# A change to a kernel

A Trainium2 kernel in raw Bass. Each change is traced through the code before it is run; then its result is given, and at the end why.

## The inputs

The reference program's inputs, by name, type and shape:

~~~text
x: float32 [4, 512, 512]
ctx_1024: float32 [4, 512, 256]
mask_BxS2_bf1: bool [4, 512]
L0_xattn_Wq: float32 [128, 256]
L0_xattn_bq: float32 [128]
L0_xattn_Wk: float32 [128, 256]
L0_xattn_bk: float32 [128]
L0_ffn_gate_w: float32 [8, 512]
L0_ffn_expert_fc1: float32 [8, 352, 512]
L0_ffn_expert_fc2: float32 [8, 352, 512]
L0_ffn_expert_proj: float32 [8, 512, 352]
L0_ffn_shared_fc1: float32 [1408, 512]
L0_ffn_shared_fc2: float32 [1408, 512]
L0_ffn_shared_proj: float32 [512, 1408]
L0_ffn_shared_gate_w: float32 [1, 512]
L1_xattn_Wq: float32 [512, 2048]
L1_xattn_Wk: float32 [256, 1024]
L1_xattn_Wv: float32 [256, 1024]
L1_xattn_Wo: float32 [2048, 512]
L1_ffn_SU_ug: float32 [512]
L1_ffn_SU_dp: float32 [2048]
L1_ffn_Wscale_ug: float32 [4096]
L1_ffn_Wscale_dp: float32 [512]
L1_ffn_W_up: float32 [2048, 512]
L1_ffn_W_gate: float32 [2048, 512]
L1_ffn_W_down: float32 [512, 2048]
~~~

## The kernel

This version passes the check below. Parts that the changes do not touch are left out, as marked.

~~~python
from contextlib import ExitStack
import numpy as np
import concourse.bass as bass
from concourse import mybir
F32 = mybir.dt.float32
F32R = mybir.dt.float32r
U8 = mybir.dt.uint8
I32 = mybir.dt.int32
ALU = mybir.AluOpType
ACT = mybir.ActivationFunctionType
AX = mybir.AxisListType
P = 128
B, S, C = 4, 512, 512
CV = 256
TOK = B * S
NT = TOK // P
TT = S // P
# ... lines 18 to 20 left out
E, F_MOE, F_SHARED = 8, 352, 1408
# ... lines 22 to 28 left out
SUBS = SLOTS // P
# ... lines 30 to 44 left out
        self.n, self.bank = n, bank
# ... lines 46 to 52 left out
def ln_buffers(sb, sem, xn):
    R = Bag()
    R.xTh, R.xTl = sb("xT_hi", [P, KC, TOK], F32R), sb("xT_lo", [P, KC, TOK], F32R)
    R.stats = sb("ln_stats", [P, NT, 6], F32)
    R.mv = sb("ln_mean_var", [P, NT, 2], F32)
    R.veps = sb("ln_var_eps", [P, NT], F32)
    R.rstd = sb("ln_rstd", [P, NT], F32)
    R.mhalf = sb("ln_minus_half", [P, TT], F32)
    R.xn = xn
    R.chain = sem("ln_chain")
    R.stats_done = sem("ln_stats_done")
    R.pool_chain = sem("ln_pool_chain")
    R.rstd_ready = sem("ln_rstd_ready")
    R.xn_ready = sem("ln_xn_ready")
    R.xn_turned = sem("ln_xn_turned")
    R.hi_ready = sem("ln_hi_ready")
    R.xT_ready = sem("ln_xT_ready")
    return R
def ln_gpsimd(pool, R, shift=None):
    ch = Chain(pool, R.pool_chain)
    ch.link(pool.memset(R.mhalf[:], -0.5))
    def rstd(b):
# ... lines 75 to 78 left out
        if shift is not None:
# ... lines 80 to 84 left out
def ln_vector(dve, R, x, dst, bank, stored=None):
# ... lines 86 to 89 left out
    def norm(t):
# ... lines 91 to 94 left out
        if t >= len(R.xn):
            dve.wait_ge(R.xn_turned, t - len(R.xn) + 1)
            if stored is not None:
# ... lines 98 to 100 left out
    def low(t):
        dve.wait_ge(R.hi_ready, t + 1)
        hi, lo = dst(t)
        dve.tensor_tensor(lo, bank(t)[:].rearrange("p (k n) -> p k n", k=KC), f32(hi),
                          ALU.subtract).then_inc(R.xT_ready, 1)
    return stats, norm, low
def ln_tensor(pe, R, ident, bank):
# ... lines 108 to 118 left out
def program(nc, io):
# ... lines 120 to 125 left out
    with ExitStack() as top:
        x = top.enter_context(nc.sbuf_tensor("x", [P, NT, C], F32))
        ident = top.enter_context(nc.sbuf_tensor("ident", [P, P], F32))
# ... lines 129 to 133 left out
        with ExitStack() as moe:
            sb, _, _ = scope(nc, moe, "route")
# ... lines 136 to 139 left out
            gated_ffn(nc, io, G, "moe", weights=io["shared_w"], down=None, NG=3, GC=4, LAST=3)
# ... lines 141 to 144 left out
        gated_ffn(nc, io, G, "ffn", weights=io["ffn_w"], down=fold_dram, NG=4, GC=4, LAST=4)
# ... lines 146 to 155 left out
def channel_attention(nc, io, G):
    WD_LAG = 2
    with ExitStack() as ctx:
        sb, ps, sem = scope(nc, ctx, "ca")
        first_sem = sem("first")
        R = ln_buffers(sb, sem, xn=[sb(f"xn{i}", [P, C], F32) for i in range(2)])
# ... lines 162 to 189 left out
        M = Bag()
        M.ident_loaded = sem("ident_loaded")
        M.small_loaded = sem("small_loaded")
        M.const_loaded = sem("const_loaded")
        M.w_hi = sem("w_hi")
        M.w_ready = sem("w_ready")
        M.ctx_hi = sem("ctx_hi")
        M.ctx_ready = sem("ctx_ready")
        M.had_ready = sem("had_ready")
        M.qk_done = sem("qk_done")
        M.qk_hi = sem("qk_hi")
        M.qk_ready = sem("qk_ready")
        M.s_done = sem("s_done")
        M.max_ready = sem("max_ready")
        M.exp_done = sem("exp_done")
        M.norm_ready = sem("norm_ready")
        M.a_turned = sem("a_turned")
        M.a_hi = sem("a_hi")
        M.a_ready = sem("a_ready")
        M.x_done = sem("x_done")
        M.x_added = sem("x_added")
        M.chain = sem("chain")
        M.wd_scaled = sem("wd_scaled")
        M.wd_hi = sem("wd_hi")
        M.wd_ready = sem("wd_ready")
        M.wd_done = sem("wd_done")
        M.wd_out = sem("wd_out")
# ... lines 217 to 219 left out
        with nc.Block() as block:
# ... lines 221 to 346 left out
            def _(dve):
                ch = Chain(dve, M.chain)
                stats, norm, low = ln_vector(dve, R, x, xT_tile(R), lambda t: psT)
# ... lines 350 to 390 left out
                for i in range(NT):
# ... lines 392 to 403 left out
                    low(i)
# ... lines 405 to 409 left out
            def _(pe):
                turn_x = ln_tensor(pe, R, ident, lambda t: psT)
# ... lines 412 to 442 left out
                    pe.matmul(psW[:], hadr[:], wdl[n % 2][:], start=False, stop=True).then_inc(M.wd_done, 1)
                def weighted(t):
                    b = t // TT
                    if t % TT == 0:
                        pe.wait_ge(M.a_ready, t + TT)
                    pe.wait_ge(R.xT_ready, t + 1)
                    if t >= 1:
                        pe.wait_ge(M.x_added, t)
                    tok = slice(t * P, (t + 1) * P)
                    for k in range(KC):
                        last = product(pe, psX[:], (R.xTh[:, k, tok], R.xTl[:, k, tok]),
                                       (Ah[b % 2][:, k, :], Al[b % 2][:, k, :]), k == 0, k == KC - 1)
                    last.then_inc(M.x_done, 1)
                pe.wait_ge(M.w_ready, 1)
                qk(0)
                scores(0)
                scores(1)
                pe.wait_ge(M.ident_loaded, 16)
                for i in range(NT + TT):
                    b, tt = divmod(i, TT)
                    if i < NT:
                        turn(i)
                        if i >= 1:
                            pe.wait_ge(R.xT_ready, i)
                        turn_x(i)
                        if i + 2 < NT:
                            scores(i + 2)
                    if 0 <= i - WD_LAG < NF:
                        wd(i - WD_LAG)
                    if i >= TT:
                        weighted(i - TT)
                    if tt == 0 and b + 1 < B:
                        qk(b + 1)
def gated_ffn(nc, io, G, name, weights, down, NG, GC, LAST):
    moe = name == "moe"
    XN = 4 if moe else 2
    STEPS = B * GC
    COUNT_STEP = 7
    LINKS = 2
    with ExitStack() as ctx:
        sb, ps, sem = scope(nc, ctx, name)
        x, ident = G.x, G.ident
        raw = [sb(f"w_raw{j}", [P, WSLICE], F32) for j in range(GC)]
        whi = [sb(f"w_hi{j}", [P, WSLICE], F32R) for j in range(GC)]
        wlo = [sb(f"w_lo{j}", [P, WSLICE], F32R) for j in range(GC)]
        act_out = [sb(f"silu{i}", [P, S], F32) for i in range(2)]
        hhi = [sb(f"hidden_hi{i}", [P, S], F32R) for i in range(2)]
        hlo = [sb(f"hidden_lo{i}", [P, S], F32R) for i in range(2)]
        psG = [ps(f"ps_gate{i}") for i in range(2)]
        psU = [ps(f"ps_up{i}") for i in range(2)]
# ... lines 493 to 499 stand in the diff
        M.gate_done = sem("gate_done")
        M.up_done = sem("up_done")
        M.silu_done = sem("silu_done")
        M.hidden_steps = sem("hidden_steps")
        M.hidden_ready = sem("hidden_ready")
        M.hidden_free = sem("hidden_free")
        M.y_added = sem("y_added")
        M.const_loaded = sem("const_loaded")
        M.stored = sem("stored")
        M.prep = sem("prep")
        M.prep_pool = sem("prep_pool")
        M.prep_pe = sem("prep_pe")
        M.prep_act = sem("prep_act")
        M.normed = sem("normed")
        M.flown = sem("flown")
        M.rot_done = sem("rot_done")
        M.rot_hi = sem("rot_hi")
        M.rot_ready = sem("rot_ready")
        M.fold_loaded = sem("fold_loaded")
        M.fold_stored = sem("fold_stored")
        M.now_ready = sem("now_ready")
        raw_loaded = [sem(f"raw_loaded{j}") for j in range(GC)]
        raw_parts = 1 if down is None else 2
        if moe:
            gr = sb("router", [P, KC, RG], F32)
            grh, grl = sb("router_hi", [P, KC, RG], F32R), sb("router_lo", [P, KC, RG], F32R)
            consts = sb("route_consts", [P, E * E + E + TILES], F32)
            lower = consts[:, 0:E * E].rearrange("p (a b) -> p a b", a=E)
            fills = consts[:, E * E:E * E + E]
            tiles = consts[:, E * E + E:]
            sums = sb("sums", [P, 2, P], F32)
            sums_r = sb("sums_r", [P, 2, P], F32R)
            lg = sb("logits", [P, NT, RG], F32)
            pr = sb("probs", [P, NT, E], F32)
            sc1 = sb("row_scratch", [P, NT], F32)
            sig = sb("shared_gate", [P, NT], F32)
            beats = sb("beats", [P, NT // 4, E, E], F32)
            ties = sb("ties", [P, NT // 4, E, E], F32)
            rank = sb("rank", [P, NT, E], F32)
            first = [sb(f"is_entry{k}", [P, NT, E], F32) for k in range(2)]
            chosen = sb("chosen", [P, NT, E], F32R)
            slot = sb("slot", [P, NT, E], F32)
            scr = sb("route_scratch", [P, NT, E], F32)
            load = sb("expert_load", [P, E], F32)
            ntile = sb("expert_tiles", [P, E], F32)
            start = sb("expert_start", [P, E], F32)
            end = sb("expert_end", [P, E], F32)
            ge = sb("tile_past", [P, TILES, E], F32)
            te = sb("tile_expert_f", [P, TILES], F32)
            posf = [sb(f"slot_f{k}", [P, NT], F32) for k in range(2)]
            low7 = sb("slot_low", [P, NT], I32)
            high = sb("slot_high", [P, NT], I32)
            place = [sb(f"table_place{k}", [P, NT], I32) for k in range(2)]
            ids = sb("token_ids", [P, NT], I32)
            nothing = sb("zeros", [P, TILES * SUBS], I32)
            xn_stored = [sem(f"xn_stored{i}") for i in range(XN)]
            M.routed = sem("routed")
            M.counted = sem("counted")
            M.route_chain = sem("route_chain")
            M.places_ready = sem("places_ready")
            M.fill_ready = sem("fill_ready")
            M.table_filled = sem("table_filled")
            M.scattered = sem("scattered")
            M.table_loaded = sem("table_loaded")
            FOLD = 32
            fold = [sb(f"fold{i}", [P, NF, FOLD], F32) for i in range(2)]
        else:
            had = sb("h128", [P, P], F32)
            hadr = sb("h128_r", [P, P], F32R)
            half_turned = sb("butterfly", [P, C], F32)
            shift = sb("ln_shift", [P, NT], F32)
            su_ug = sb("su_ug", [P, C], F32)
            tabs = sb("tables", [P, 3, NF], F32)
            scales = sb("scales", [P, 2, NF], F32)
            now = sb("scales_now", [P, 2, GC], F32)
            uTh, uTl = sb("uT_hi", [P, KC, S], F32R), sb("uT_lo", [P, KC, S], F32R)
        def u_tile(t):
            tt = t % TT
# ... lines 578 to 592 stand in the diff
            if NG == 3:
                body(1, GC, "middle")
            else:
                with eng.Fori(1, NG - 1) as g:
                    body(g, GC, "middle")
            body(NG - 1, LAST, "last")
        with nc.Block() as block:
            @block.sync
            def _(sp):
                if moe:
                    sp.dma_start(gr[:], io["router"]).then_inc(M.const_loaded, 16)
                    sp.dma_start(consts[:], io["route_consts"].partition_broadcast(P)).then_inc(M.const_loaded, 16)
                    sp.dma_start(sums[:], io["sums"]).then_inc(M.const_loaded, 16)
                else:
                    sp.dma_start(had[:], io["h128"]).then_inc(M.const_loaded, 16)
                    sp.dma_start(su_ug[:], io["su_ug"].partition_broadcast(P)).then_inc(M.const_loaded, 16)
                    sp.dma_start(tabs[:], io["ffn_tables"]).then_inc(M.const_loaded, 16)
                def load_chunk(g, j):
                    if down is None:
                        sp.dma_start(raw[j][:], weights[g * GC + j]).then_inc(raw_loaded[j], 16)
                    else:
                        sp.dma_start(raw[j][:, 0:2 * C], weights[g * GC + j]).then_inc(raw_loaded[j], 16)
                        sp.dma_start(raw[j][:, 2 * C:], down[g * GC + j]).then_inc(raw_loaded[j], 16)
                for j in range(GC):
                    load_chunk(0, j)
                if moe:
                    for t in range(NT):
                        sp.wait_ge(R.xn_ready, t + 1)
                        sp.dma_start(G.xn_dram[t * P:(t + 1) * P, :], xn[t % XN][:]).then_inc(xn_stored[t % XN], 16)
                def refill(g, gc):
                    for j in range(gc):
                        sp.wait_ge(M.w_ready, ((g - 1) * GC + j + 1) * 3)
                        load_chunk(g, j)
                if NG == 3:
                    refill(1, GC)
                else:
                    with sp.Fori(1, NG - 1) as g:
                        refill(g, GC)
                refill(NG - 1, LAST)
                if moe:
                    for i in range(XN):
                        sp.wait_ge(xn_stored[i], 16 * (NT // XN))
                if not moe:
                    for t in range(NT):
                        sp.wait_ge(M.y_added, NT * (NG - 1) + t + 2)
                        sp.dma_start(io["out"][t // TT, (t % TT) * P:(t % TT + 1) * P, :], x[:, t, :]).then_inc(M.stored, 16)
                    sp.wait_ge(M.stored, 16 * NT)
            @block.gpsimd
            def _(pool):
                rstd = ln_gpsimd(pool, R, None if moe else shift)
                for b in range(B):
                    rstd(b)
                if moe:
# ... lines 646 to 654 left out
                            src = fold[st % 2][:].rearrange("p (a two b) c -> p a two (b c)", two=2, b=1 << st)
                            dst = fold[1 - st % 2][:].rearrange("p (a two b) c -> p a two (b c)", two=2, b=1 << st)
                            pool.tensor_tensor(dst[:, :, 0, :], src[:, :, 0, :], src[:, :, 1, :], ALU.add).then_inc(M.prep_pool, 1)
                            ch.n += 1
                            ch.link(pool.tensor_tensor(dst[:, :, 1, :], src[:, :, 0, :], src[:, :, 1, :], ALU.subtract))
                        pool.dma_start(fold_v[:, :, c], fold[0][:]).then_inc(M.fold_stored, 16)
                    pool.wait_ge(M.fold_stored, 16 * (C // FOLD))
                    pool.iota(ids[:], pattern=[[P, NT]], base=0, channel_multiplier=1).then_inc(M.fill_ready, 1)
                    pool.memset(nothing[:], 0).then_inc(M.fill_ready, 1)
                    pool.wait_ge(M.fill_ready, 2)
                    pool.dma_start(G.table_dram.rearrange("(p n) one -> p (n one)", p=P), nothing[:]).then_inc(M.table_filled, 16)
                    pool.wait_ge(M.table_filled, 16)
                    pool.wait_ge(M.places_ready, 2)
                    for k in range(2):
                        for t in range(NT):
                            pool.indirect_dma_start(
                                out=G.table_dram, out_offset=bass.IndirectOffsetOnAxis(ap=place[k][:, t:t + 1], axis=0),
                                in_=ids[:, t:t + 1], in_offset=None).then_inc(M.scattered, 16)
                    pool.wait_ge(M.scattered, 16 * 2 * NT)
                    pool.dma_start(G.slot_token[:], G.table_dram.rearrange("(p n) one -> p (n one)", p=P)).then_inc(M.table_loaded, 16)
                    pool.wait_ge(M.table_loaded, 16)
            @block.scalar
            def _(act):
                def split_hi(g, j):
                    act.wait_ge(raw_loaded[j], 16 * raw_parts * (g + 1))
                    for part in range(3):
                        c = slice(part * C, (part + 1) * C)
                        act.activation(whi[j][:, c], raw[j][:, c], ACT.Copy).then_inc(M.w_hi, 1)
                high = ln_scalar(act, R, ln_dst, ln_bank)
                def rot_high(n):
                    for half in range(2):
                        act.wait_ge(M.rot_done, 2 * n + half + 1)
                        act.activation(R.xTh[:, 2 * half:2 * half + 2, pair_columns(n)],
                                       rot_bank[half][:].rearrange("p (m n) -> p m n", m=2), ACT.Copy).then_inc(M.rot_hi, 1)
                def high_pair(n):
                    if not moe and n >= 2:
                        act.wait_ge(M.rot_done, 2 * (n - 1))
                    high(2 * n)
                    high(2 * n + 1)
                act.wait_ge(M.const_loaded, 48)
                if moe:
                    act.activation(grh[:], gr[:], ACT.Copy).then_inc(M.prep_act, 1)
                    act.activation(sums_r[:], sums[:], ACT.Copy).then_inc(M.prep_act, 1)
                else:
                    act.activation(hadr[:], had[:], ACT.Copy).then_inc(M.prep_act, 1)
                def norm_pair(n):
                    for t in (2 * n, 2 * n + 1):
                        if t % TT == 0:
                            act.wait_ge(R.rstd_ready, t // TT + 1)
                        if t >= XN:
# ... lines 705 to 722 stand in the diff
                    act.wait_ge(M.prep_pe, b + 1)
                    act.activation(lg[:, t, :], psG[0][:, 0:TT * RG].rearrange("p (t e) -> p t e", t=TT), ACT.Copy).then_inc(M.prep_act, 1)
                    act.wait_ge(M.prep_act, 3 + 2 * b)
                    act.activation(sig[:, t], lg[:, t, E], ACT.Sigmoid).then_inc(M.prep_act, 1)
                def beside(s):
                    if turned_at(s) is not None:
                        high_pair(turned_at(s))
                    if rotated_at(s) is not None:
# ... lines 731 to 737 stand in the diff
                        b, j = divmod(s, gc)
                        if s < gc - (GC - 2):
                            act.wait_ge(M.hidden_free, g * STEPS + s + 1)
                            split_hi(g, GC - 2 + s)
                        if b == B - 1 and j >= 2 and which != "last":
                            act.wait_ge(M.hidden_free, g * STEPS + s + 1)
                            split_hi(g + 1, j - 2)
                        act.wait_ge(M.gate_done, g * STEPS + s + 1)
                        act.wait_ge(M.hidden_ready, g * STEPS + s + 1)
                        if not moe and s == 0:
                            act.wait_ge(M.now_ready, g + 1)
                        ins = act.activation(act_out[s % 2][:], psG[s % 2][:], ACT.Silu, scale=1.0 if moe else now[:, 1, j:j + 1])
                        ins.then_inc(M.silu_done, 1)
                        if which == "first":
                            beside(s)
                        if moe and which == "middle" and s == 1:
                            act.wait_ge(M.prep, 3)
                            act.activation(pr[:], pr[:], ACT.Exp).then_inc(M.prep_act, 1)
                groups(act, body)
            @block.vector
            def _(dve):
                def split_lo(g, j):
                    for part in range(3):
                        c = slice(part * C, (part + 1) * C)
                        dve.wait_ge(M.w_hi, (g * GC + j) * 3 + part + 1)
                        last = dve.tensor_tensor(wlo[j][:, c], raw[j][:, c], f32(whi[j][:, c]), ALU.subtract)
                        last.then_inc(M.w_ready, 1)
                stats, norm, low = ln_vector(dve, R, x, ln_dst, ln_bank, stored=xn_stored if moe else None)
                fly = Chain(dve, M.flown)
                def scale_and_fly(t):
                    dve.wait_ge(M.normed, t + 1)
                    row = xn[t % XN]
                    fly.link(dve.tensor_tensor(row[:], row[:], su_ug[:], ALU.mult))
                    def butterfly(dst, src, view):
                        src, dst = (v[:].rearrange(view, two=2, n=P) for v in (src, dst))
                        dve.tensor_tensor(dst[:, :, 0, :], src[:, :, 0, :], src[:, :, 1, :], ALU.add).then_inc(M.flown, 1)
                        fly.n += 1
                        return dve.tensor_tensor(dst[:, :, 1, :], src[:, :, 0, :], src[:, :, 1, :], ALU.subtract)
                    fly.link(butterfly(half_turned, row, "p (a two n) -> p a two n"))
                    fly.link(butterfly(row, half_turned, "p (two a n) -> p a two n"))
                    dve.sem_inc(R.xn_ready, 1)
                def rot_low(n):
                    for half in range(2):
                        dve.wait_ge(M.rot_hi, 2 * n + half + 1)
                        rows = (slice(None), slice(2 * half, 2 * half + 2), pair_columns(n))
                        dve.tensor_tensor(R.xTl[rows], rot_bank[half][:].rearrange("p (m n) -> p m n", m=2),
                                          f32(R.xTh[rows]), ALU.subtract).then_inc(M.rot_ready, 1)
                for t in range(TT):
                    stats(t)
                ch = Chain(dve, M.prep)
                if moe:
                    dve.wait_ge(M.prep_act, 1)
                    ch.link(dve.tensor_tensor(grl[:], gr[:], f32(grh[:]), ALU.subtract))
                    rt = Chain(dve, M.route_chain)
                    def rank_experts(q):
                        if q == 0:
                            dve.wait_ge(M.prep_act, 3 + 2 * B)
# ... lines 795 to 805 left out
                    def choose():
                        for k in range(2):
                            rt.link(dve.tensor_scalar(first[k][:], rank[:], float(k), None, ALU.is_equal))
                            rt.link(dve.tensor_tensor(scr[:], pr[:], first[k][:], ALU.mult))
                            rt.link(dve.reduce_sum(G.weight[k][:], scr[:], axis=AX.X))
                        dve.tensor_tensor(chosen[:], first[0][:], first[1][:], ALU.add).then_inc(M.routed, 1)
                    def count():
                        dve.wait_ge(M.counted, 1)
                        dve.tensor_copy(slot[:], psG[1][:, 0:NT * E].rearrange("p (t e) -> p t e", t=NT)).then_inc(M.routed, 1)
                        dve.tensor_copy(load[:], psU[1][:, 0:E]).then_inc(M.routed, 1)
                        dve.wait_ge(M.routed, 3)
                    def place_tiles():
                        rt.link(dve.tensor_tensor(beats[:, 0, :, :], load[:].unsqueeze(2).broadcast_to([P, E, E]),
                                                  fills.unsqueeze(1).broadcast_to([P, E, E]), ALU.is_gt))
                        rt.link(dve.reduce_sum(ntile[:], beats[:, 0, :, :], axis=AX.X))
                        rt.link(dve.tensor_tensor(ties[:, 0, :, :], ntile[:].unsqueeze(1).broadcast_to([P, E, E]), lower, ALU.mult))
                        rt.link(dve.reduce_sum(start[:], ties[:, 0, :, :], axis=AX.X))
                        rt.link(dve.tensor_tensor(end[:], start[:], ntile[:], ALU.add))
                        rt.link(dve.tensor_tensor(ge[:], end[:].unsqueeze(1).broadcast_to([P, TILES, E]),
                                                  tiles.unsqueeze(2).broadcast_to([P, TILES, E]), ALU.is_le))
                        rt.link(dve.reduce_sum(te[:], ge[:], axis=AX.X))
                        rt.link(dve.tensor_scalar(G.tile_expert[:], te[:], float(E - 1), None, ALU.min))
                        rt.link(dve.tensor_scalar(start[:], start[:], float(SLOTS), None, ALU.mult))
                        rt.link(dve.tensor_tensor(slot[:], slot[:], start[:].unsqueeze(1).broadcast_to([P, NT, E]), ALU.add))
                    def place_entries(k):
                        rt.link(dve.tensor_tensor(scr[:], slot[:], first[k][:], ALU.mult))
                        rt.link(dve.reduce_sum(posf[k][:], scr[:], axis=AX.X))
                        rt.link(dve.tensor_copy(G.pos[k][:], posf[k][:]))
                        rt.link(dve.tensor_scalar(low7[:], G.pos[k][:], P - 1, None, ALU.bitwise_and))
                        rt.link(dve.tensor_scalar(high[:], G.pos[k][:], P.bit_length() - 1, None, ALU.logical_shift_right))
                        rt.link(dve.tensor_scalar(posf[k][:], low7[:], float(TILES * SUBS), None, ALU.mult))
                        dve.tensor_tensor(place[k][:], posf[k][:], high[:], ALU.add).then_inc(M.places_ready, 1)
                    def route(s):
                        if s == 0:
                            dve.wait_ge(M.prep_act, 2 + 2 * B)
                            ch.link(dve.reduce_max(sc1[:], lg[:, :, 0:E], axis=AX.X))
                            ch.link(dve.tensor_tensor(pr[:], lg[:, :, 0:E], sc1[:].unsqueeze(2).broadcast_to([P, NT, E]), ALU.subtract))
                        if 2 <= s < 6:
                            rank_experts(s - 2)
                        if s == 6:
                            choose()
                        if s == COUNT_STEP:
                            count()
                            place_tiles()
                        if s in (8, 9):
                            place_entries(s - 8)
                else:
                    dve.wait_ge(M.const_loaded, 48)
                    up_s, gate_s = scales[:, 0, :], scales[:, 1, :]
                    ch.link(dve.tensor_tensor(up_s, tabs[:, 0, :], tabs[:, 2, :], ALU.mult))
                    ch.link(dve.tensor_scalar(up_s, up_s, float((C * INTER) ** -0.5), None, ALU.mult))
                    ch.link(dve.tensor_scalar(gate_s, tabs[:, 1, :], float(C ** -0.5), None, ALU.mult))
                    dve.tensor_copy(now[:], scales[:, :, 0:GC]).then_inc(M.now_ready, 1)
                prepare = norm if moe else scale_and_fly
                for t in range(TT):
                    prepare(t)
                    if t >= 1:
                        low(t - 1)
                low(TT - 1)
                split_lo(0, 0)
                if not moe:
                    rot_low(0)
# ... lines 868 to 877 stand in the diff
                            stats(t)
                    if turned_at(s) is not None:
                        low(2 * turned_at(s))
                        low(2 * turned_at(s) + 1)
                    if rotated_at(s) is not None:
                        rot_low(rotated_at(s))
                    if turned_at(s + 1) is not None:
                        prepare(2 * turned_at(s + 1))
                        prepare(2 * turned_at(s + 1) + 1)
                dve.sem_inc(M.hidden_steps, 2 * LINKS)
                dve.sem_inc(M.y_added, 1)
                dve.sem_inc(M.hidden_ready, 2)
                split_lo(0, 1)
                def body(g, gc, which):
                    def add_x(b):
                        dve.wait_ge(M.hidden_free, g * STEPS + (b + 1) * gc + 2)
                        for lt in range(TT):
                            t = TT * b + lt
                            if moe:
                                if lt == 0:
                                    dve.wait_ge(M.prep_act, 4 + 2 * b)
                                ins = dve.scalar_tensor_tensor(out=x[:, t, :], in0=psY[lt][:], scalar=sig[:, t:t + 1],
                                                               in1=x[:, t, :], op0=ALU.mult, op1=ALU.add)
                            else:
                                ins = dve.tensor_tensor(x[:, t, :], psY[lt][:], x[:, t, :], ALU.add)
                            ins.then_inc(M.y_added, 1)
                    for s in range(B * gc):
                        b, j = divmod(s, gc)
                        if s < gc - (GC - 2):
                            split_lo(g, GC - 2 + s)
                        if b == B - 1 and j >= 2 and which != "last":
                            split_lo(g + 1, j - 2)
                        at = g * STEPS + s
                        n = (at + 2) * LINKS
                        hid = act_out[s % 2]
                        dve.wait_ge(M.up_done, at + 1)
                        dve.wait_ge(M.silu_done, at + 1)
                        if moe:
                            ins = dve.tensor_tensor(hid[:], psU[s % 2][:], act_out[s % 2][:], ALU.mult)
                        else:
                            ins = dve.scalar_tensor_tensor(out=hid[:], in0=psU[s % 2][:], scalar=now[:, 0, j:j + 1],
                                                           in1=act_out[s % 2][:], op0=ALU.mult, op1=ALU.mult)
                        ins.then_inc(M.hidden_steps, 1)
                        dve.wait_ge(M.hidden_steps, n + 1)
                        dve.wait_ge(M.hidden_free, at + 1)
                        dve.tensor_copy(hhi[s % 2][:], hid[:]).then_inc(M.hidden_steps, 1)
                        dve.wait_ge(M.hidden_steps, n + LINKS)
                        dve.tensor_tensor(hlo[s % 2][:], hid[:], f32(hhi[s % 2][:]), ALU.subtract).then_inc(M.hidden_ready, 1)
                        if j == 0 and b >= 1:
                            add_x(b - 1)
                        if which == "first":
                            beside(s)
                        if moe and which == "middle":
                            route(s)
                    if not moe and which != "last":
                        dve.tensor_copy(now[:], scales[:, :, bass.ds((g + 1) * GC, GC)]).then_inc(M.now_ready, 1)
                    add_x(B - 1)
                groups(dve, body)
            @block.tensor
            def _(pe):
                turn_x = ln_tensor(pe, R, ident, ln_bank)
                def rotate(n):
                    pe.wait_ge(R.xT_ready, 2 * n + 2)
                    pe.wait_ge(M.prep_act, 1)
                    if n >= 1:
                        pe.wait_ge(M.rot_ready, 2 * n)
                    c = slice(n % 2 * 2 * P, (n % 2 + 1) * 2 * P)
                    for k in range(KC):
                        rows = rot_bank[k // 2][:, k % 2 * 2 * P:(k % 2 + 1) * 2 * P]
                        pe.matmul(rows, hadr[:], uTh[:, k, c], start=True, stop=False)
                        last = pe.matmul(rows, hadr[:], uTl[:, k, c], start=False, stop=True)
                        if k % 2:
                            last.then_inc(M.rot_done, 1)
                def logits(b):
                    pe.wait_ge(M.prep, 1)
                    for t in range(TT):
                        for k in range(KC):
                            tok = slice((TT * b + t) * P, (TT * b + t + 1) * P)
                            last = product(pe, psG[0][:, t * RG:(t + 1) * RG], (R.xTh[:, k, tok], R.xTl[:, k, tok]),
                                           (grh[:, k, :], grl[:, k, :]), k == 0, k == KC - 1)
                    last.then_inc(M.prep_pe, 1)
                if moe:
                    def count_entries(at):
                        pe.wait_ge(M.routed, 1)
                        pe.wait_ge(M.hidden_steps, (at + 2) * LINKS + 1)
                        for d in range(NT):
                            pe.matmul(psG[1][:, d * E:NT * E], sums_r[:, min(d, 1), :],
                                      chosen[:, 0:NT - d, :].rearrange("p t e -> p (t e)"), start=d == 0, stop=d == NT - 1)
                        for t in range(NT):
                            last = pe.matmul(psU[1][:, 0:E], sums_r[:, 1, :], chosen[:, t, :], start=t == 0, stop=t == NT - 1)
                        last.then_inc(M.counted, 1)
                for t in range(TT):
                    turn_x(t)
# ... lines 971 to 993 stand in the diff
                        for k in range(KC):
                            c = slice(o + k * P, o + (k + 1) * P)
                            tok = slice(b * S, (b + 1) * S)
                            last = product(pe, bank[s % 2][:], (whi[j][:, c], wlo[j][:, c]),
                                           (R.xTh[:, k, tok], R.xTl[:, k, tok]), k == 0, k == KC - 1)
                        last.then_inc(done, 1)
                def down_step(g, gc, s):
                    b, j = divmod(s, gc)
                    at = g * STEPS + s
                    pe.wait_ge(M.hidden_ready, at + 3)
                    if j == 0:
                        pe.wait_ge(M.y_added, (g * B + b) * TT + 1)
                    for lt in range(TT):
                        m = slice(lt * P, (lt + 1) * P)
                        last = product(pe, psY[lt][:], (hhi[s % 2][:, m], hlo[s % 2][:, m]),
                                       (whi[j][:, 2 * C:], wlo[j][:, 2 * C:]), j == 0, j == gc - 1)
                    last.then_inc(M.hidden_free, 1)
                def beside(s):
                    pe.wait_ge(M.hidden_steps, (s + 2) * LINKS + 1)
# ... lines 1013 to 1021 stand in the diff
                        if moe and which == "middle" and s == COUNT_STEP + 1:
                            pe.wait_ge(M.routed, 3)
                        if not (which == "last" and s == B * gc - 1):
                            gate_up(g, gc, s + 1, which)
                        if which == "first":
                            beside(s)
# ... lines 1028 to 1033 stand in the diff
    GATE, UP, DOWN = 0, KC * F_MOE, 2 * KC * F_MOE
    widths = [min(P, F_MOE - f * P) for f in range(FCH)]
    with ExitStack() as ctx:
        sb, ps, sem = scope(nc, ctx, "ex")
        ident = G.ident
        raw = [sb(f"w_raw{i}", [P, EW], F32) for i in range(2)]
        whi = [sb(f"w_hi{i}", [P, EW], F32R) for i in range(2)]
        wlo = [sb(f"w_lo{i}", [P, EW], F32R) for i in range(2)]
        rows = [[sb(f"rows{i}_{u}", [P, C], F32) for u in range(SUBS)] for i in range(2)]
        xh = [sb(f"xT_hi{i}", [P, KC, SLOTS], F32R) for i in range(2)]
        xl = [sb(f"xT_lo{i}", [P, KC, SLOTS], F32R) for i in range(2)]
        silu = [sb(f"silu{f}", [P, SLOTS], F32) for f in range(FCH)]
        prod = [sb(f"hidden{f}", [P, SLOTS], F32) for f in range(FCH)]
        hh = [sb(f"hidden_hi{f}", [P, SLOTS], F32R) for f in range(FCH)]
        hl = [sb(f"hidden_lo{f}", [P, SLOTS], F32R) for f in range(FCH)]
        ysb = [sb(f"y{u}", [P, C], F32) for u in range(SUBS)]
        mask8 = sb("mask", [P, B * S], U8)
        psT = [ps(f"ps_t{u}") for u in range(SUBS)]
        psH = [ps(f"ps_h{f}") for f in range(FCH)]
        psY = [ps(f"ps_y{u}") for u in range(SUBS)]
        M = Bag()
        gu_loaded = [sem(f"gate_up_loaded{i}") for i in range(2)]
        down_loaded = [sem(f"down_loaded{i}") for i in range(2)]
        rows_loaded = [sem(f"rows_loaded{i}") for i in range(2)]
        y_stored = [sem(f"y_stored{u}") for u in range(SUBS)]
        M.mask_loaded = sem("mask_loaded")
        M.gu_hi = sem("gate_up_hi")
        M.gu_ready = sem("gate_up_ready")
        M.down_hi = sem("down_hi")
        M.down_ready = sem("down_ready")
        M.turned = sem("turned")
        M.x_hi = sem("x_hi")
        M.x_ready = sem("x_ready")
        M.h_done = sem("h_done")
        M.silu_done = sem("silu_done")
        M.prod_done = sem("prod_done")
        M.hidden_hi = sem("hidden_hi")
        M.hidden_ready = sem("hidden_ready")
        M.y_done = sem("y_done")
        M.y_copied = sem("y_copied")
        def steps(eng, body):
            body(0, 0, "first")
            pairs = (TILES - 2) // 2
            with eng.Fori(0, pairs) as i:
                for q in range(1, 3):
                    body(2 * i + q, q % 2, "middle")
            for j in range(2 * pairs + 1, TILES):
                body(j, j % 2, "last" if j == TILES - 1 else "middle")
        with nc.Block() as block:
            @block.sync
            def _(sp):
# ... lines 1085 to 1101 left out
                def body(j, p, which):
# ... lines 1103 to 1105 left out
                    if which != "first":
# ... lines 1107 to 1122 left out
            def _(act):
# ... lines 1124 to 1135 left out
                def copy_y(j):
                    for u in range(SUBS):
                        act.wait_ge(M.y_done, SUBS * j + u + 1)
                        act.wait_ge(y_stored[u], 16 * (j + 1))
                        act.activation(ysb[u][:], psY[u][:], ACT.Copy).then_inc(M.y_copied, 1)
# ... lines 1141 to 1144 left out
                def body(j, p, which):
# ... lines 1146 to 1149 left out
                    for f, w in enumerate(widths):
                        act.wait_ge(M.h_done, FCH * j + f + 1)
                        if which != "first":
# ... lines 1153 to 1156 left out
                    if which != "first":
# ... lines 1158 to 1163 left out
            def _(dve):
# ... lines 1165 to 1179 left out
                def body(j, p, which):
                    if which != "last":
                        split_gate_up(j + 1, 1 - p)
                    for f, w in enumerate(widths):
                        dve.wait_ge(M.silu_done, FCH * j + f + 1)
                        if which != "first":
# ... lines 1186 to 1189 left out
                    for f, w in enumerate(widths):
                        dve.wait_ge(M.prod_done, FCH * j + f + 1)
                        if which != "first":
# ... lines 1193 to 1203 left out
            def _(pe):
# ... lines 1205 to 1212 left out
                def down(j, p):
# ... lines 1214 to 1216 left out
                    for u in range(SUBS):
                        m = slice(u * P, (u + 1) * P)
                        for f, w in enumerate(widths):
                            c = slice(DOWN + f * C, DOWN + (f + 1) * C)
                            ins = product(pe, psY[u][:], (hh[f][0:w, m], hl[f][0:w, m]),
# ... lines 1222 to 1224 left out
                def body(j, p, which):
                    pe.wait_ge(M.gu_ready, 2 * (j + 1))
                    pe.wait_ge(M.x_ready, SUBS * (j + 1))
                    if which != "first":
# ... lines 1229 to 1238 left out
                    if which != "first":
# ... lines 1240 to 1242 left out
def cross_attention(nc, io, G):
# ... lines 1244 to 1250 left out
    with ExitStack() as ctx:
# ... lines 1252 to 1276 left out
        R = ln_buffers(sb, sem, xn=prob[2:])
# ... lines 1278 to 1281 left out
        M = Bag()
        ctx_loaded = [sem(f"ctx_loaded{i}") for i in range(2)]
        M.qkv_loaded = sem("qkv_loaded")
        M.o_loaded = sem("o_loaded")
        M.qk_hi = sem("qk_hi")
        M.qk_ready = sem("qk_ready")
        M.wv_hi = sem("wv_hi")
        M.wv_ready = sem("wv_ready")
        M.wo_hi = sem("wo_hi")
        M.wo_ready = sem("wo_ready")
        M.ctx_hi = sem("ctx_hi")
        M.ctx_ready = sem("ctx_ready")
        M.proj_done = sem("proj_done")
        M.proj_hi = sem("proj_hi")
        M.proj_ready = sem("proj_ready")
        M.s_done = sem("s_done")
        M.max_ready = sem("max_ready")
        M.exp_done = sem("exp_done")
        M.norm_ready = sem("norm_ready")
        M.p_turned = sem("p_turned")
        M.pt_hi = sem("pt_hi")
        M.pt_ready = sem("pt_ready")
        M.o_done = sem("o_done")
        M.x_added = sem("x_added")
        M.chain = sem("chain")
        M.entry_used = sem("entry_used")
        M.v_turned = sem("v_turned")
        M.v_hi = sem("v_hi")
        M.v_ready = sem("v_ready")
        EARLY = 8
# ... lines 1312 to 1330 left out
        def groups(eng, body):
            body(0, "first")
# ... lines 1333 to 1339 left out
        with nc.Block() as block:
# ... lines 1341 to 1386 left out
            def _(act):
# ... lines 1388 to 1412 left out
                for t in range(NT + 1):
# ... lines 1414 to 1422 left out
                    if t == EARLY:
# ... lines 1424 to 1427 left out
                def body(g, which):
                    for ul, b, h, pair, u, i, left in units(g, which):
                        has_pv = not (which == "first" and ul == 0)
# ... lines 1431 to 1462 left out
                        if ul == 1:
                            if which != "first":
# ... lines 1465 to 1469 left out
            def _(dve):
# ... lines 1471 to 1507 left out
                stats, _, low = ln_vector(dve, R, x, xT_tile(R), ln_bank)
                for i in range(NT + LAG):
# ... lines 1510 to 1526 left out
                    if i >= LAG:
                        low(i - LAG)
                    if i - LAG == EARLY:
# ... lines 1530 to 1536 left out
                def body(g, which):
                    for ul, b, h, pair, u, i, left in units(g, which):
                        nb = (ul + 1) // HPG % B
                        links = 5 + 2 * i
                        has_pv = not (which == "first" and ul == 0)
                        has_output = not (which == "first" and ul < HPG)
# ... lines 1543 to 1587 left out
            def _(pe):
# ... lines 1589 to 1646 left out
                turn_x = ln_tensor(pe, R, ident, ln_bank)
                for t in range(NT):
                    if t >= 4:
                        pe.wait_ge(R.xT_ready, t - 3)
                    turn_x(t)
                    if t == EARLY - 1:
                        pe.wait_ge(R.xT_ready, TT)
# ... lines 1654 to 1656 left out
                pe.wait_ge(R.xT_ready, NT)
# ... lines 1658 to 1660 left out
                def body(g, which):
                    for ul, b, h, pair, u, i, left in units(g, which):
                        nk = (ul + 1) // HPG % 2
                        has_pv = not (which == "first" and ul == 0)
                        has_output = not (which == "first" and ul < HPG)
# ... lines 1666 to 1772 left out
~~~

## The check

Each version is built for the chip and then run in the instruction-level simulator with its race detector on. The run must end, and the outputs must be finite and agree with the reference within bounds. A version can fail by a data race, a semaphore race, a deadlock, NaN or inf, wrong values, a read of memory that it has not written, or a refusal by the build. The simulator fills memory that was never written with NaN and refuses most reads of bytes that still belong to an earlier tile. The race detector takes semaphore waits and drains, with what follows from them, as order. Queue order serves between TensorE's matmuls and transposes, except in the row-tile case below; on another engine it does not order a compute instruction's write after an earlier compute instruction's read, whatever the distance. It also counts as data races, when nothing orders them, two engines on one PSUM bank and 32-partition quadrant, reads included; two matmuls from different row tiles of one tiling mode into one bank and quadrant; and two Pool instructions in which different Q7 cores both read or both write the same 16 partitions, the cores being counted from each operand's start partition. A wait on an engine's compute instruction covers its earlier compute instructions. Most reads of SBUF or PSUM bytes last written under another tensor's name are refused, padding included.

## Change 1, to the kernel above

~~~diff
--- before.py
+++ after.py
@@ -493,7 +493,7 @@
         psY = [ps(f"ps_y{i}") for i in range(TT)]
         xn = [sb(f"xn{i}", [P, C], F32) for i in range(XN)]
         R = ln_buffers(sb, sem, xn=xn)
-        PAIRS, EARLY = NT // 2, 3
+        PAIRS, EARLY = NT // 2, 2
         M = Bag()
         M.w_hi = sem("w_hi")
         M.w_ready = sem("w_ready")
@@ -578,15 +578,17 @@
             return uTh[:, :, tt * P:(tt + 1) * P], uTl[:, :, tt * P:(tt + 1) * P]
         ln_dst = xT_tile(R) if moe else u_tile
         def ln_bank(t):
-            return psY[t % TT] if t < 2 * EARLY else (psG[1], psU[1])[t % 2]
+            if t < 2 * EARLY:
+                return psY[t]
+            return (psG, psU)[t % 2][0 if t // 2 == EARLY else 1]
         rot_bank = (psG[0], psU[0])
         def pair_columns(n):
             return slice(n * 2 * P, (n + 1) * 2 * P)
         def turned_at(s):
-            n = (s - 1) // 2 + EARLY
-            return n if s % 2 and n < PAIRS else None
+            n = (s + 1) // 2 + EARLY
+            return n if (s % 2 or s == 0) and n < PAIRS else None
         def rotated_at(s):
-            n = s // 2 + EARLY - 1
+            n = s // 2 + EARLY
             return n if not moe and s % 2 == 0 and n < PAIRS else None
         def groups(eng, body):
             body(0, GC, "first")
@@ -705,18 +707,17 @@
                             act.wait_ge(R.xn_turned, t - XN + 1)
                         act.activation(xn[t % XN][:], x[:, t, :], ACT.Identity, bias=shift[:, t:t + 1],
                                        scale=R.rstd[:, t:t + 1]).then_inc(M.normed, 1)
-                split_hi(0, 0)
                 if not moe:
                     norm_pair(0)
                 high_pair(0)
                 if not moe:
                     norm_pair(1)
+                split_hi(0, 0)
                 high_pair(1)
                 if not moe:
                     rot_high(0)
                     rot_high(1)
                     norm_pair(2)
-                high_pair(2)
                 split_hi(0, 1)
                 def gates(b):
                     t = slice(TT * b, TT * b + TT)
@@ -731,7 +732,7 @@
                         rot_high(rotated_at(s))
                     if not moe and turned_at(s + 1) is not None:
                         norm_pair(turned_at(s + 1))
-                    if moe and s % GC == 0:
+                    if moe and s % GC == 2:
                         gates(s // GC)
                 def body(g, gc, which):
                     for s in range(B * gc):
@@ -868,10 +869,8 @@
                     rot_low(1)
                 for t in range(TT, 2 * TT):
                     stats(t)
-                for t in range(TT, 2 * EARLY):
+                for t in range(2 * EARLY, 2 * EARLY + 2):
                     prepare(t)
-                for t in range(TT, 2 * EARLY):
-                    low(t)
                 def beside(s):
                     if s < 2:
                         for t in range((s + 2) * TT, (s + 3) * TT):
@@ -971,23 +970,20 @@
                 if not moe:
                     rotate(0)
                     rotate(1)
-                for t in range(TT, 2 * EARLY):
-                    pe.wait_ge(R.xT_ready, t - TT + 1)
-                    turn_x(t)
                 pe.sem_inc(M.hidden_free, 2)
                 def gate_up(g, gc, s, which):
                     b, j = divmod(s % (B * gc), gc)
                     at = g * STEPS + s
-                    if which == "first" and s < STEPS:
-                        if j == 0:
+                    if which == "first":
+                        if j == 0 and s < STEPS:
                             pe.wait_ge(R.xT_ready if moe else M.rot_ready, TT * (b + 1))
                         if s >= 2:
                             if turned_at(s - 2) is not None:
                                 pe.wait_ge(R.xT_ready, 2 * turned_at(s - 2) + 2)
                             if rotated_at(s - 2) is not None:
                                 pe.wait_ge(M.rot_ready, 2 * rotated_at(s - 2) + 2)
-                            if moe and (s - 2) % GC == 0:
-                                pe.wait_ge(M.prep_act, 3 + 2 * b)
+                            if moe and (s - 2) % GC == 2:
+                                pe.wait_ge(M.prep_act, 3 + 2 * ((s - 2) // GC))
                     pe.wait_ge(M.w_ready, (g * GC + s // (B * gc) * gc + j + 1) * 3)
                     pe.wait_ge(M.hidden_steps, at * LINKS + 1)
                     for bank, o, done in ((psG, 0, M.gate_done), (psU, C, M.up_done)):
@@ -1013,9 +1009,9 @@
                     if turned_at(s) is not None:
                         turn_x(2 * turned_at(s))
                         turn_x(2 * turned_at(s) + 1)
-                    if rotated_at(s) is not None:
+                    if rotated_at(s) is not None and s > 0:
                         rotate(rotated_at(s))
-                    if moe and s % GC == 0:
+                    if moe and s % GC == 2:
                         logits(s // GC)
                 def body(g, gc, which):
                     for s in range(B * gc):
@@ -1028,6 +1024,8 @@
                         if moe and which == "middle" and s == COUNT_STEP:
                             count_entries(g * STEPS + s)
                         down_step(g, gc, s)
+                        if which == "first" and s == 0 and not moe:
+                            rotate(rotated_at(s))
                 gate_up(0, GC, 0, "first")
                 groups(pe, body)
 def sparse_experts(nc, io, G):
~~~

### Trace

**Step 1, the hunks.**
- Hunk 1: `EARLY` 3 → 2; `PAIRS` stays 8.
- Hunk 2: `ln_bank`, `turned_at` and `rotated_at` change; banks psY, psG[0/1], psU[0/1].
- Hunk 3: ACT prelude. `split_hi(0, 0)` moves behind `norm_pair(1)`; `high_pair(2)` goes.
- Hunk 4: ACT `gates` at `s % GC == 2`, reading psG[0].
- Hunk 5: DVE prelude prepares `2*EARLY` to `2*EARLY+1`; the lows go.
- Hunk 6: PE prelude turns and their xT_ready waits go; the waits in `gate_up` change.
- Hunk 7: PE `beside` skips the rotate at s = 0; logits at s % 4 == 2.
- Hunk 8: PE calls `rotate(rotated_at(0))` after `down_step` at s = 0, ffn only.

**Step 2, the schedule functions.** `turned_at`: s=0 → 2, 1 → 3, 3 → 4, 5 → 5, 7 → 6, 9 → 7, 11 → 8, hence None. `rotated_at` for ffn: 0 → 2, 2 → 3, up to 10 → 7, the same values as before. Pairs 0 and 1 stay in the prelude. Each of the 8 pairs is turned once and rotated once. DVE prepares 0–3, then 4 and 5, then `turned_at(s + 1)`: 6,7 at s=0, 8,9 at s=2, up to 14,15 at s=8. No tile is missed or doubled.

**Step 3, bank of pair 2.** Tiles 4 and 5 now go to psG[0] and psU[0], the banks of step 0. Can the turn overwrite gate or up results still unread? PE `beside(0)` waits `hidden_steps >= (0+2)*2+1 = 5`. DVE gives 4 by `sem_inc`, and the fifth comes from the multiply of step 0, which reads psU[0] after `silu_done >= 1`; that silu read psG[0]. Both reads are ordered before the turn. The other pairs run at odd s in psG[1]/psU[1]: at s=1 the wait is 7, again the multiply of that step.

Next writer of bank 0 in moe is `gate_up(2)`, with `xT_ready >= 2*2+2 = 6`, after `low(5)`. For bank 1 `gate_up(3)` waits 8, and for s=11 `turned_at(9)`=7 gives 16. Each is met by the DVE low of that pair, and low follows `hi_ready`, which covers ACT's read.

**Step 4, rotate(2) in the same banks.** `rotate(2)` writes psG[0] and psU[0], where tiles 4 and 5 were just turned. Its first line waits `xT_ready >= 2*2+2 = 6`, so both lows, and through them the highs, have finished. `rot_ready >= 4` was met in the prelude. `gate_up(2)`, issued at s=1, waits `rot_ready >= 6`, and `rot_low(2)` gives exactly 6. The bank is clear.

**Step 5, does s = 0 in ffn go round in a circle?** PE: gate_up(1), hidden_steps 5, turn_x(4), turn_x(5), down_step(0), rotate(2). ACT: silu 0, high_pair(2), rot_high(2), norm_pair(3). DVE: hidden of step 0, stats 8–11, low 4, low 5, rot_low(2), prepare 6 and 7.
- gate_up(1) needs `w_ready >= 6` (split_lo(0,1), before the body) and hidden_steps 3 (4 given).
- turn_x(4) and turn_x(5) need xn rows 4 and 5, prepared in the DVE prelude from ACT's `norm_pair(2)`, which still stands before the loop.
- high_pair(2) needs `rot_done >= 2`, which rotate(0) gives.
- down_step(0) needs `hidden_ready >= 3`: 2 plus the hlo of step 0, issued before DVE's beside; `y_added >= 1` comes from the sem_inc.
- rotate(2) then needs xT_ready 6, which DVE reaches with no need of rotate.
- norm_pair(3) needs xn_turned 5 and 6, both from beside(0).

Every arrow points back. With rotate ahead of down_step it would also have run; the position only fills the wait.

**Step 6, overwriting uTh and xn.** Tiles 4,5 land in slots 0,1 of uTh/uTl. ACT waits `rot_done >= 2*(n-1) = 2`, i.e. rotate(0)'s reads are over; low(4) inherits this by hi_ready. For n=7: 12, rotate(5) done, which runs at s=6, while high_pair(7) runs at s=9. For xn in ffn, norm of t=6 waits xn_turned 5. In moe XN=4, `norm(8)` at DVE s=2 waits 5, supplied at PE s=0. Both hold.

**Step 7, psY after the removed waits.** The removed PE lines waited xT_ready 1 and 2 before reusing psY[0] and psY[1] for tiles 4 and 5. That reuse is gone, since t=4 no longer maps to psY. The next psY writer is down_step(0). In moe, gate_up(0) has waited `xT_ready >= 4`; in ffn `rot_ready >= 4`, incremented after low(3) on DVE, and a wait on an engine's compute instruction covers its earlier compute instructions. All psY reads are ordered.

**Step 8, moe logits and gates.** Logits(0..3) run at s=2, 6, 10, 14, writing psG[0] after hidden_steps (s+2)*2+1. At s=6 batch 1 is needed; gate_up(4) had waited `xT_ready >= 8`. For b=3, gate_up(12) waited 16. The next psG[0] writer is gate_up(s+2): s=4 waits prep_act 3, s=8 waits 5, s=12 waits 7, s=16 must wait 9. Does the last exist? The `s < STEPS` test now guards only the `j == 0` wait, so at s=16, (14)%4 = 2 and `3 + 2*3 = 9` is waited. ACT's counts: grh 1, sums_r 2, then the copy 3+2b and the sigmoid 4+2b; the copy for b=3 is 9. The value agrees.

The turn at s=0 no longer meets logits, which start at s=2. Logits starts clear the bank's written-bits, but earlier t columns are finished groups, and nothing else is open in psG[0].

**Step 9, consumers of the gates.** `add_x(b-1)` at s=4b waits prep_act 4+2(b-1): s=4 needs 4, from gates(0) at s=2; s=12 needs 8, from s=10. `add_x(3)` waits 10, from s=14. ACT's gates(0) depends on PE logits(0) in beside(2), ahead of anything held by DVE s=4. Route's waits for 10 and 11 in the middle keep their counts.

**Step 10, ACT prelude.** `split_hi(0, 0)` waits raw_loaded[0] only, filled by SP early. Order on w_hi stays chunk 0, then 1, so DVE's split_lo thresholds hold. DVE consumes low(2), low(3) before split_lo(0,0); ACT emits chunk 0 before high_pair(1), and neither waits on the other. norm_pair(2) needs rstd_ready 2, from stats 4–7 that DVE issues after rot_low(1); ACT's rot_high(1) precedes norm_pair(2), so this resolves.

**Step 11, left-out lines.** The bodies of turn_x, high and norm are not printed. They are unchanged and driven by t; their printed companions increase in order 0 to 15 on each engine as before.

**Step 12, weighing.** No new operand shape or engine appears and no space is added. The riskiest new access is the turn of tiles 4,5 into psG[0]/psU[0] with rotate(2) following; hidden_steps 5 and xT_ready 6 close it. The second is gate_up(16) over the last logits, closed by prep_act 9. The forecast is that the version passes.

Verdict before the run: it passes the check (chance of passing: 91 in 100).

### Result

The version passed the check.

## Why change 1 passed

A near version failed with a data race:

~~~text
PsumBankConflict: PSUM bank conflict (core 0): Activation READ(moe_ps_gate0) and the earlier PE WRITE(moe_ps_gate0) both use PSUM bank 0, partitions 0-31, and nothing orders them: the earlier instruction is PE instruction #1274 and engine Activation is only synchronized with PE instructions through #1256.
Prior Instruction I-3813 :  PE Matmult out=[dt.float32@moe_ps_gate0_set:[[512, 128], [1, 512]]] in=[dt.float32r@moe_xT_hi_set+2048:[[8192, 128], [1, 512]], dt.float32r@moe_w_lo0_set+128:[[1536, 128], [1, 128]]] start_tensor_calc=False stop_tensor_calc=False tile_size=(128, 128) tile_position=(0, 0) 
[cut]
~~~

From that version to this one:

~~~diff
--- before.py
+++ after.py
@@ -975,6 +975,6 @@
                     b, j = divmod(s % (B * gc), gc)
                     at = g * STEPS + s
-                    if which == "first" and s < STEPS:
-                        if j == 0:
+                    if which == "first":
+                        if j == 0 and s < STEPS:
                             pe.wait_ge(R.xT_ready if moe else M.rot_ready, TT * (b + 1))
                         if s >= 2:
~~~

Most easily it could break at `gate_up(16)`, the step after the last step of the first group. The MoE logits now run at `s % GC == 2`, so the last is `logits(3)` in `beside(14)`. It fills psG[0], and ACT reads that in `gates(3)`. The next PE writer of psG[0] is `gate_up(16)`, at s = 15. Its other waits do not cover the read: `hidden_steps` 33 comes from step 14's multiply, and `w_ready` 15 rests on `split_hi(1, 0)`, which ACT issues before `gates(3)`. With plain `if which == "first":`, s = 16 passes `(s - 2) % GC == 2` and waits `prep_act >= 3 + 2*3 = 9`, the copy that reads psG[0].

The near version kept `and s < STEPS`, so 16 < 16 failed and the wait vanished. Its message names an Activation read and a PE write of `moe_ps_gate0`. The matmul reads `moe_w_lo0_set+128` and `moe_xT_hi_set+2048`, that is chunk 0, k = 1, batch 0, which fits `gate_up(16)`; that the read is the copy in `gates(3)` is likely.

The rule, one bank and quadrant between engines needs an order, stands in the message. The Trainium skill's PSUM page says such a collision raises an error and corrupts reads on the chip; not run there.

The trace in hindsight. The forecast was right. Step 8 decided it: it asked whether the wait at s = 16 exists and found `3 + 2*3 = 9`, exactly what the near version lacked. Recounts agree: `hidden_steps` 5 for the turn of tiles 4 and 5, `xT_ready` 6 before `rotate(2)`, `prep_act` 3, 5, 7, 9 for the four copies and 10 for the last sigmoid. Step 12 ranked the s = 16 wait only second, behind the closed turn and rotate in bank 0. Steps 3, 5, 6 and 11 lean on the left-out bodies of `turn_x`, `high` and `norm`; the pass settles that doubt for the simulator only.

To carry over. When work borrowing a PSUM bank moves to later steps of a loop, find the next writer after its last trip, which may belong to the next group, and check that the guard around its wait still admits that step.
